# A change to a kernel

A Trainium2 kernel in Tile for eight cores. Each change is traced through the code before it is run; then its result is given, and at the end why.

## The reference

~~~python
import numpy as np
import jax
import jax.numpy as jnp
def _softmax(x, axis=-1):
    return jax.nn.softmax(x, axis=axis)
def _gelu(x):
    return jax.nn.gelu(x, approximate=True)
def _silu(x):
    return jax.nn.silu(x)
def _sigmoid(x):
    return jax.nn.sigmoid(x)
def _layernorm(x, axis=-1, eps=1e-05):
    m = jnp.mean(x, axis=axis, keepdims=True)
    v = jnp.var(x, axis=axis, keepdims=True)
    return (x - m) / jnp.sqrt(v + eps)
def _scatter_add(tgt, idx, src, axis=0):
    return tgt.at[idx].add(src)
def _segment_sum(src, seg, n):
    return jax.ops.segment_sum(src, seg, n)
kernel_name = 'mk_seq_postln_d1_jaxref_r4_426656'
def setup_float32(seed: int=0):
    np.random.seed(seed)
    _w = jnp.asarray
    def _L0_attn_setup():
        import jax, jax.numpy as jnp
        import numpy as np
        from jax import lax
        H = 16
        MB = 16
        LR = 1.0
        ROPE_BASE = 10000.0
        LN_EPS = 1e-05
        def _rotate_half(u):
            u1, u2 = jnp.split(u, 2, axis=-1)
            return jnp.concatenate([-u2, u1], axis=-1)
        key = jax.random.key(0)
        ks = jax.random.split(key, 4)
        B, S, D = (4, 1024, 512)
        x = jax.random.normal(ks[0], (B, S, D), dtype=jnp.float32)
        scale = 1.0 / np.sqrt(D)
        Wk = jax.random.normal(ks[1], (D, D), dtype=jnp.float32) * scale
        Wv = jax.random.normal(ks[2], (D, D), dtype=jnp.float32) * scale
        Wo = jax.random.normal(ks[3], (D, D), dtype=jnp.float32) * scale
        ln_gamma = jnp.ones((D,), dtype=jnp.float32)
        ln_beta = jnp.zeros((D,), dtype=jnp.float32)
        return {'x': x, 'Wk': Wk, 'Wv': Wv, 'Wo': Wo, 'ln_gamma': ln_gamma, 'ln_beta': ln_beta}
    _L0_attn_in = _L0_attn_setup()
    def _L0_ffn_setup():
        import jax, jax.numpy as jnp
        import numpy as np
        H = 512
        E = 8
        TOPK = 2
        I_MOE = 256
        I_SH = 1024
        def _silu_and_mul(gu):
            g, u = jnp.split(gu, 2, axis=-1)
            return jax.nn.silu(g) * u
        key = jax.random.key(0)
        ks = jax.random.split(key, 6)
        s = lambda *sh: 1.0 / np.sqrt(sh[-2])
        hidden_states = jax.random.normal(ks[0], (2, 256, H), dtype=jnp.float32)
        w_gate = jax.random.normal(ks[1], (H, E), dtype=jnp.float32) * (1.0 / np.sqrt(H))
        w_gate_up = jax.random.normal(ks[2], (E, H, 2 * I_MOE), dtype=jnp.float32) * (1.0 / np.sqrt(H))
        w_down = jax.random.normal(ks[3], (E, I_MOE, H), dtype=jnp.float32) * (1.0 / np.sqrt(I_MOE))
        w_sh_gate_up = jax.random.normal(ks[4], (H, 2 * I_SH), dtype=jnp.float32) * (1.0 / np.sqrt(H))
        w_sh_down = jax.random.normal(ks[5], (I_SH, H), dtype=jnp.float32) * (1.0 / np.sqrt(I_SH))
        return {'hidden_states': hidden_states, 'w_gate': w_gate, 'w_gate_up': w_gate_up, 'w_down': w_down, 'w_sh_gate_up': w_sh_gate_up, 'w_sh_down': w_sh_down}
    _L0_ffn_in = _L0_ffn_setup()
    _d = {'L0_attn_x': _L0_attn_in['x'], 'L0_attn_Wk': _L0_attn_in['Wk'], 'L0_attn_Wv': _L0_attn_in['Wv'], 'L0_attn_Wo': _L0_attn_in['Wo'], 'L0_attn_ln_gamma': _L0_attn_in['ln_gamma'], 'L0_attn_ln_beta': _L0_attn_in['ln_beta'], 'L0_ffn_w_gate': _L0_ffn_in['w_gate'], 'L0_ffn_w_gate_up': _L0_ffn_in['w_gate_up'], 'L0_ffn_w_down': _L0_ffn_in['w_down'], 'L0_ffn_w_sh_gate_up': _L0_ffn_in['w_sh_gate_up'], 'L0_ffn_w_sh_down': _L0_ffn_in['w_sh_down']}
    _x0 = _d['L0_attn_x']
    _d['L0_attn_x'] = jax.random.normal(jax.random.fold_in(jax.random.key(0), 1), (4, 512, 512), dtype=_x0.dtype)
    del _x0
    return _d
def reference_float32(L0_attn_x, L0_attn_Wk, L0_attn_Wv, L0_attn_Wo, L0_attn_ln_gamma, L0_attn_ln_beta, L0_ffn_w_gate, L0_ffn_w_gate_up, L0_ffn_w_down, L0_ffn_w_sh_gate_up, L0_ffn_w_sh_down):
    def _L0_attn_ref(x, Wk, Wv, Wo, ln_gamma, ln_beta):
        import jax, jax.numpy as jnp
        import numpy as np
        from jax import lax
        H = 16
        MB = 16
        LR = 1.0
        ROPE_BASE = 10000.0
        LN_EPS = 1e-05
        def _rotate_half(u):
            u1, u2 = jnp.split(u, 2, axis=-1)
            return jnp.concatenate([-u2, u1], axis=-1)
        B, S, Dm = x.shape
        Dh = Dm // H
        k = (x @ Wk.T).reshape(B, S, H, Dh).transpose(0, 2, 1, 3)
        v = (x @ Wv.T).reshape(B, S, H, Dh).transpose(0, 2, 1, 3)
        inv_freq = 1.0 / ROPE_BASE ** (jnp.arange(0, Dh, 2, dtype=jnp.float32) / Dh)
        t = jnp.arange(S, dtype=jnp.float32)
        freqs = t[:, None] * inv_freq[None, :]
        emb = jnp.concatenate([freqs, freqs], axis=-1)
        cos, sin = (jnp.cos(emb), jnp.sin(emb))
        k = k * cos + _rotate_half(k) * sin
        nmb = S // MB
        k_c = k.reshape(B, H, nmb, MB, Dh).transpose(2, 0, 1, 3, 4)
        v_c = v.reshape(B, H, nmb, MB, Dh).transpose(2, 0, 1, 3, 4)
        W0 = jnp.broadcast_to(jnp.eye(Dh, dtype=x.dtype), (B, H, Dh, Dh))
        inv_n = 2.0 / (MB * Dh)
        def step(W, kv):
            kc, vc = kv
            z = jnp.einsum('bhsd,bhde->bhse', kc, W)
            grad = jnp.einsum('bhsd,bhse->bhde', kc, (z - vc) * inv_n)
            return (W - LR * grad, z)
        _, zs = lax.scan(step, W0, (k_c, v_c))
        out = zs.transpose(1, 2, 0, 3, 4).reshape(B, H, S, Dh)
        out = out.transpose(0, 2, 1, 3).reshape(B, S, Dm)
        mu = jnp.mean(out, axis=-1, keepdims=True)
        var = jnp.var(out, axis=-1, keepdims=True)
        out = (out - mu) * lax.rsqrt(var + LN_EPS) * ln_gamma + ln_beta
        return out @ Wo.T
    def _L0_ffn_ref(hidden_states, w_gate, w_gate_up, w_down, w_sh_gate_up, w_sh_down):
        import jax, jax.numpy as jnp
        import numpy as np
        H = 512
        E = 8
        TOPK = 2
        I_MOE = 256
        I_SH = 1024
        def _silu_and_mul(gu):
            g, u = jnp.split(gu, 2, axis=-1)
            return jax.nn.silu(g) * u
        orig_shape = hidden_states.shape
        x = hidden_states.reshape(-1, orig_shape[-1])
        router_logits = x @ w_gate
        probs = jax.nn.softmax(router_logits, axis=-1)
        topk_w, topk_ids = jax.lax.top_k(probs, TOPK)
        topk_w = topk_w / jnp.sum(topk_w, axis=-1, keepdims=True)
        combine = jnp.sum(topk_w[..., None] * jax.nn.one_hot(topk_ids, E, dtype=x.dtype), axis=1)
        gu = jnp.einsum('th,ehf->etf', x, w_gate_up)
        act = _silu_and_mul(gu)
        eo = jnp.einsum('eti,eih->eth', act, w_down)
        routed = jnp.einsum('te,eth->th', combine, eo)
        shared = _silu_and_mul(x @ w_sh_gate_up) @ w_sh_down
        return (routed + shared).reshape(orig_shape)
    x = L0_attn_x
    x = _layernorm(x + _L0_attn_ref(x, L0_attn_Wk, L0_attn_Wv, L0_attn_Wo, L0_attn_ln_gamma, L0_attn_ln_beta), axis=-1)
    x = _layernorm(x + _L0_ffn_ref(x, L0_ffn_w_gate, L0_ffn_w_gate_up, L0_ffn_w_down, L0_ffn_w_sh_gate_up, L0_ffn_w_sh_down), axis=-1)
    return x
_drawn_inputs = setup_float32
def setup_float32(seed=0):
    import zlib
    import numpy as np
    out = dict(_drawn_inputs(seed))
    spreads = {'L0_attn_ln_gamma': (1.0, 0.2), 'L0_attn_ln_beta': (0.0, 0.1)}
    factors = {}
    for name, (base, spread) in spreads.items():
        noise = np.random.default_rng([zlib.crc32(name.encode()), seed]).standard_normal(out[name].shape)
        drawn = base * np.exp(spread * noise) if base else spread * noise
        out[name] = jnp.asarray(drawn.astype(out[name].dtype))
    for name, factor in factors.items():
        out[name] = (out[name] * factor).astype(out[name].dtype)
    return out
def setup_inputs():
    return {k: jnp.asarray(v).astype(jnp.bfloat16) for k, v in setup_float32(0).items()}
def reference(**inputs):
    out = reference_float32(**{k: v.astype(jnp.float32) for k, v in inputs.items()})
    return jax.tree.map(lambda v: v.astype(jnp.bfloat16), out)
~~~

## The kernel

This version passes the check below. Parts that the changes do not touch are left out, as marked.

~~~python
import numpy as np
import ml_dtypes
from concourse import mybir, bass
from concourse.libnrt import PhysicalAddress, get_dma_mask_from_physical, logical_to_physical_core_id
BF = mybir.dt.bfloat16
HF = mybir.dt.float16
F32 = mybir.dt.float32
U32 = mybir.dt.uint32
ALU = mybir.AluOpType
ACTF = mybir.ActivationFunctionType
E = mybir.EngineType
ETA = 2.0 / (16 * 32)
EPS = 1e-5
NPRE = 4
WARM = 11
FILL = 10
GRP = [list(range(8))]
def input_shard_spec():
    return {"L0_attn_x": (("core_a", "core_b"), "hbm", None)}
def _tables():
    inv = 1.0 / 10000.0 ** (np.arange(0, 32, 2, dtype=np.float32) / 32)
    t = np.arange(512, dtype=np.float32)
# ... lines 23 to 33 left out
def kernel(tc, ins, outs):
# ... lines 35 to 37 left out
    SP, ACT, DVE, PE, POOL = nc.sync, nc.scalar, nc.vector, nc.tensor, nc.gpsimd
    with tc.tile_pool(name="drm", bufs=1, space=bass.MemoryType.DRAM) as drm, tc.sbuf_pool(name="cst", bufs=1) as cst, tc.sbuf_pool(name="att", bufs=1) as att, \
# ... lines 40 to 42 left out
        x_sb = att.tile([128, 2, 512], BF, name="x_sb")
        w_in = {nm: att.tile([128, 4, 512], BF, name=nm) for nm in ("Wk",)}
        ident = cst.tile([128, 128], BF, name="ident_sb")
        ident_h = cst.tile([128, 128], HF, name="ident_h")
        tab = cst.tile([128, 132], HF, name="tab")
        flag = cst.tile([128, 1], F32, name="flag")
        gam = cst.tile([128, 4], BF, name="gam")
        bet = cst.tile([128, 4], BF, name="bet")
        wgate = cst.tile([128, 4, 8], BF, name="wgate")
        for t in range(2):
            SP.dma_start(out=x_sb[:, t], in_=x_d[t * 128:(t + 1) * 128, :])
        def load_w(nm):
            src = ins["L0_attn_" + nm].rearrange("(o p) d -> p o d", p=128)
            SP.dma_start(out=w_in[nm][:, 0:2], in_=src[:, 0:2])
            SP.dma_start(out=w_in[nm][:, 2:4], in_=src[:, 2:4])
# ... lines 58 to 60 left out
        wT = {nm: att.tile([128, 4, 512], BF, name=nm + "T") for nm in ("Wk", "Wv", "Wo")}
# ... lines 62 to 75 left out
        for n in range(12):
            gus.append(wts.tile([128, 4, 2, 256], BF, name=f"gu{n}"))
            dns.append(wts.tile([128, 2, 512], BF, name=f"dn{n}"))
        def load_ffn(n):
            g, d = gus[n], dns[n]
            if n < 4:
                for k in range(4):
                    wdma.append(SP.dma_start(out=g[:, k], in_=sgu_d[:, n, k]))
                wdma.append(SP.dma_start(out=d[:], in_=sdn_d[:, n]))
            else:
                wdma.append(SP.dma_start(out=g[:].rearrange("p k u f -> p k (u f)"), in_=gu_d[:, n - 4].rearrange("p k u f -> p k (u f)")))
                wdma.append(SP.dma_start(out=d[:], in_=dn_d[:, n - 4]))
        for n in range(NPRE):
            load_ffn(n)
        ngx = [att.tile([128, 4, 4, 128], HF, name=f"ngx{t}") for t in range(2)]
        qx = [att.tile([128, 16, 4, 32], HF, name=f"qx{t}") for t in range(2)]
        edx = [att.tile([128, 3, 4, 128], HF, name=f"edx{t}") for t in range(2)]
        e6x = att.tile([128, 4, 128], HF, name="e6x")
        fx = att.tile([128, 4, 128], HF, name="fx")
        ux = att.tile([128, 4, 128], HF, name="ux")
        abx = att.tile([128, 4, 8, 128], HF, name="abx")
        winx = att.tile([128, 4, 128], HF, name="winx")
        n256 = cst.tile([128, 4, 128], HF, name="n256")
        mones = cst.tile([128, 128], HF, name="mones")
        idm = cst.tile([128, 128], HF, name="idm")
        pm = cst.tile([128, 2], HF, name="pm")
        pmb = cst.tile([128, 1], BF, name="pmb")
        epsc = cst.tile([128, 1], HF, name="epsc")
        cbd = drm.tile([2, 1024], BF, name="cbd")
        cbT = att.tile([8, 2, 128], BF, name="cbT")
        mhalf = cst.tile([128, 1], F32, name="mhalf")
        gam32 = cst.tile([128, 4], F32, name="gam32")
        dum = cst.tile([128, 1], F32, name="dum")
        warm = att.tile([128, 512], BF, name="warm")
        DVE.memset(warm[:], 0.0)
        ioti = cst.tile([128, 128], F32, name="ioti")
        POOL.iota(ioti[:], pattern=[[1, 128]], base=0, channel_multiplier=-1, allow_small_or_imprecise_dtypes=True)
        DVE.memset(dum[:], 0.0)
        ACT.activation(dum[:], dum[:], ACTF.Silu)
        DVE.memset(mhalf[:], -0.5)
        DVE.tensor_scalar(ident[:], ioti[:], 0.0, None, op0=ALU.is_equal)
        DVE.tensor_copy(ident_h[:], ident[:])
        DVE.memset(ngx[0][:], 0.0)
        DVE.memset(ngx[1][:], 0.0)
        DVE.memset(abx[:, 2], 0.0)
        POOL.memset(edx[0][:], 0.0)
        POOL.memset(edx[1][:], 0.0)
        POOL.memset(qx[0][:], 0.0)
        POOL.tensor_scalar(n256[:], ident_h[:].unsqueeze(1).to_broadcast([128, 4, 128]), -256.0, None, op0=ALU.mult)
        POOL.memset(qx[1][:], 0.0)
        POOL.memset(e6x[:], 0.0)
# ... lines 127 to 133 left out
        iot = cst.tile([128, 8], F32, name="iot")
        POOL.iota(iot[:], pattern=[[1, 8]], base=0, channel_multiplier=0, allow_small_or_imprecise_dtypes=True)
        om = cst.tile([128, 1], F32, name="om")
        POOL.tensor_scalar(om[:], m1, -1.0, 1.0, op0=ALU.mult, op1=ALU.add)
        POOL.tensor_scalar(idm[:], ident_h[:], om[:], None, op0=ALU.mult)
        rc = att.tile([128, 4, 32], F32, name="rc")
        wo_sb = att.tile([128, 4, 32], F32, name="wo_sb")
        got0 = wts.tile([128, 8, 512], BF, name="got0")
        got1 = wts.tile([128, 2, 8, 256], BF, name="got1")
        yo = att.tile([128, 2, 2, 256], BF, name="yo")
        pools = {"s": psA}
        def bank(nm, dt=F32, tag="s"):
            return pools[tag].tile([128, 512], dt, name=nm, tag=tag, bufs=4)
        def copy(eng, out, in_):
            if eng is ACT:
                return ACT.copy(out, in_)
            return eng.tensor_copy(out, in_)
        def g4(ap, k=4):
            return ap.rearrange("p (k i) -> p k i", k=k)
        def apart(insts):
            for n1, i1 in enumerate(insts):
                for i0 in insts[:n1]:
                    if i0.ins.engine != i1.ins.engine:
                        tc.declare_no_dep(i1.ins, i0.ins, reason="different quadrants")
# ... lines 158 to 160 left out
        xT = att.tile([128, 4, 256], BF, name="xT")
        for t in range(2):
# ... lines 163 to 165 left out
            copy(DVE if t == 0 else ACT, xT[:, :, t * 128:(t + 1) * 128], g4(p[:]))
        def w_transpose(nm, o, eng):
            p = bank(f"{nm}p{o}", BF, "s")
            for k in range(4):
                PE.transpose(p[:, k * 128:(k + 1) * 128], w_in[nm][:, o, k * 128:(k + 1) * 128], ident[:])
            copy(eng, wT[nm][:, :, o * 128:(o + 1) * 128], g4(p[:]))
        def proj_part(p, nm, t, o):
            for k in range(4):
                PE.matmul(p[:, o * 128:(o + 1) * 128], lhsT=xT[:, k, t * 128:(t + 1) * 128], rhs=wT[nm][:, k, o * 128:(o + 1) * 128], start=(k == 0), stop=(k == 3))
        def proj(nm, t):
            p = bank(f"{nm}ps{t}")
            for k in range(4):
                PE.matmul(p[:], lhsT=xT[:, k, t * 128:(t + 1) * 128], rhs=wT[nm][:, k, :], start=(k == 0), stop=(k == 3))
            return p
        kv = [att.tile([128, 2, 512], HF, name=f"kv{t}") for t in range(2)]
        kT = [att.tile([128, 4, 128], HF, name=f"kT{t}") for t in range(2)]
        def rope(t, src, h0=0, nh=16):
            t1 = wrk.tile([128, 16, 32], HF, name="t1")
            t2 = wrk.tile([128, 16, 2, 16], HF, name="t2")
            cosb = tab[:, t * 64:t * 64 + 32].unsqueeze(1).to_broadcast([128, nh, 32])
            s1 = tab[:, t * 64 + 32:t * 64 + 48].unsqueeze(1).to_broadcast([128, nh, 16])
            s2 = tab[:, t * 64 + 48:t * 64 + 64].unsqueeze(1).to_broadcast([128, nh, 16])
            pv = src.rearrange("p (h a i) -> p h a i", h=nh, a=2)
            DVE.tensor_mul(t2[:, 0:nh, 0], pv[:, :, 1], s1)
            DVE.tensor_mul(t2[:, 0:nh, 1], pv[:, :, 0], s2)
            DVE.tensor_mul(t1[:, 0:nh], src.rearrange("p (h d) -> p h d", h=nh), cosb)
            DVE.tensor_add(kv[t][:, 0, h0 * 32:(h0 + nh) * 32], t1[:, 0:nh].rearrange("p h d -> p (h d)"), t2[:, 0:nh].rearrange("p h a i -> p (h a i)"))
        def kT_tr(t, eng):
            p = bank(f"kTp{t}", HF)
            for g in range(4):
                PE.transpose(p[:, g * 128:(g + 1) * 128], kv[t][:, 0, g * 128:(g + 1) * 128], ident_h[:])
            copy(eng, kT[t][:], g4(p[:]))
        def gram(t):
            gq = gpool.tile([128, 4, 4, 128], F32, name=f"gq{t}", tag="q")
            for g in range(4):
                for j in range(4):
                    kh = kT[t][32 * j:32 * j + 32, g, :]
                    PE.matmul(gq[:, j, g], lhsT=kh, rhs=kh, start=True, stop=True)
            return gq
        def gram_evac(t, gq, engs):
            ii = []
            for a in range(4):
                blk = (slice(32 * a, 32 * a + 16), slice(None), slice(None), slice(32 * a + 16, 32 * a + 32))
                if engs[a] is DVE:
                    ii.append(DVE.tensor_scalar(ngx[t][blk], gq[blk], ETA, None, op0=ALU.mult))
                else:
                    ii.append(ACT.mul(ngx[t][blk], gq[blk], ETA))
            apart(ii)
# ... lines 214 to 218 left out
        kraw = wrk.tile([128, 2, 512], HF, name="kraw", bufs=1)
        kp0 = [bank(f"kp0{i}") for i in range(2)]
        def k0_part(o):
            for k in range(4):
                PE.matmul(kp0[o // 2][:, (o % 2) * 128:(o % 2) * 128 + 128], lhsT=xT[:, k, 0:128], rhs=wT["Wk"][:, k, o * 128:(o + 1) * 128], start=(k == 0), stop=(k == 3))
# ... lines 224 to 235 left out
        bbx = [att.tile([128, 2, 8, 128], HF, name=f"bbx{i}", tag=("Wk", "WkT")[i]) for i in range(2)]
# ... lines 237 to 239 left out
        def v0_part(k):
            PE.matmul(vp0[:], lhsT=xT[:, k, 0:128], rhs=wT["Wv"][:, k, :], start=(k == 0), stop=(k == 3))
# ... lines 242 to 250 left out
        def v1_part(k):
            PE.matmul(vp1[:], lhsT=xT[:, k, 128:256], rhs=wT["Wv"][:, k, :], start=(k == 0), stop=(k == 3))
        v1_part(0)
        v1_part(1)
        p_sb = [att.tile([128, 512], HF, name=f"p_sb{t}") for t in range(2)]
        r_sb = [att.tile([128, 512], HF, name=f"r_sb{t}") for t in range(2)]
        def pq(t, evac=True):
            ps = []
            for hh in range(2):
# ... lines 260 to 268 left out
            return ps
        def pq_out(t, ps, engs=(DVE, ACT)):
            for hh, p in enumerate(ps):
                pv = p[:].rearrange("p (h u d) -> p h u d", u=2, d=32)
                sl = slice(hh * 256, hh * 256 + 256)
                def hd(ap):
                    return ap[:, sl].rearrange("p (h d) -> p h d", d=32)
                if engs[0]:
                    DVE.tensor_sub(hd(p_sb[t]), hd(kv[t][:, 0]), pv[:, :, 0])
                if engs[1]:
                    ACT.copy(hd(r_sb[t]), pv[:, :, 1])
        pq_mm = pq(0, False)
        pq_out(0, pq_mm, (DVE, None))
        gq1 = gram(1)
        v1_part(2)
        v1_part(3)
        gram_evac(1, gq1, (ACT, DVE, DVE, ACT))
        ACT.copy(kv[1][:, 1], vp1[:])
        pq_out(0, pq_mm, (None, ACT))
        gctx.__exit__(None, None, None)
        bctx = tc.psum_pool(name="psB", bufs=1)
        pools["b"] = bctx.__enter__()
        def q_out(t, engs):
            for a in range(4):
                rows = slice(32 * a, 32 * a + 32)
                if engs[a] is None:
                    continue
                engs[a].tensor_sub(qx[t][rows, :, a, :], kv[t][rows, 1, :].rearrange("p (h d) -> p h d", d=32), r_sb[t][rows, :].rearrange("p (h d) -> p h d", d=32))
        def a_mats(t):
            aq = pools["b"].tile([128, 4, 4, 128], F32, name=f"aq{t}", tag="q", bufs=1)
            PE.matmul(aq[:, 0].rearrange("p g i -> p (g i)"), lhsT=ident_h[:], rhs=n256[:].rearrange("p g i -> p (g i)"), start=True, stop=False)
            for a in (1, 2, 3, 0):
                rows = slice(32 * a, 32 * a + 32)
                for g in range(4):
                    gs = slice(g * 128, g * 128 + 128)
                    kk, pp = kv[t][rows, 0, gs], p_sb[t][rows, gs]
                    if a == 0:
                        PE.matmul(aq[:, 0, g], lhsT=kk, rhs=pp, start=False, stop=(g == 3))
                    else:
                        PE.matmul(aq[:, a, g], lhsT=pp, rhs=kk, start=True, stop=True)
            return aq
        def scaled(eng, dst, src, c):
            if eng is ACT:
                return ACT.mul(dst, src, c)
            return eng.tensor_scalar(dst, src, c, None, op0=ALU.mult)
        def quads(dst, src, c, engs):
            ii = []
            for j in range(4):
                q = slice(32 * j, 32 * j + 32)
                ii.append(scaled(engs[j], dst[q, ..., q], src[q, ..., q], c))
            apart(ii)
            return ii
        sa = att.tile([128, 3, 8, 32], HF, name="sa")
        sb = att.tile([128, 4, 8, 32], HF, name="sb")
        bb = att.tile([128, 4, 8, 32], HF, name="bb")
        def a_evac(t, aq, engs, engs0):
            i3 = quads(edx[t][:], aq[:, 1:4], -ETA, engs)
            ii = []
            for j in range(4):
                q = slice(32 * j, 32 * j + 32)
                ii.append(scaled(engs0[j], sa[q, 0, t * 4:t * 4 + 4], aq[q, 0, :, q], -ETA))
            apart(ii)
            for i0 in ii:
                for i1 in i3:
                    if i0.ins.engine != i1.ins.engine:
                        tc.declare_no_dep(i0.ins, i1.ins, reason="different banks")
        bqs = {}
        def b_mats(t):
            p = bank(f"bq{t}", F32, "z" if t else "s")
            for g in range(4):
                for j in range(4):
                    h = g * 4 + j
                    PE.matmul(p[32 * j:32 * j + 32, g * 128:(g + 1) * 128], lhsT=kv[t][:, 0, h * 32:(h + 1) * 32],
                              rhs=qx[t][:, h].rearrange("p a d -> p (a d)"), start=True, stop=True)
            bqs[t] = p
        def b_evac(t):
            v = bqs[t][:].rearrange("p (g a d) -> p a g d", g=4, a=4)
            ACT.mul(sb[:, 0, t * 4:t * 4 + 4], v[:, 0], ETA)
            ACT.mul(bb[:, 1:4, t * 4:t * 4 + 4], v[:, 1:4], ETA)
        def expand(dst, src, engs):
            for j in range(4):
                copy(engs[j], dst[32 * j:32 * j + 32, ..., 32 * j:32 * j + 32], src[32 * j:32 * j + 32])
        pT = att.tile([128, 4, 256], HF, name="pT")
        pT_e = {}
        def pT_tr(t, eng, out=True):
            p = bank(f"pTp{t}", HF, "z")
            for g in range(4):
                PE.transpose(p[:, g * 128:(g + 1) * 128], p_sb[t][:, g * 128:(g + 1) * 128], ident_h[:])
            pT_e[t] = (eng, p)
        def pT_out(t):
            eng, p = pT_e[t]
            copy(eng, pT[:, :, t * 128:(t + 1) * 128], g4(p[:]))
        V4 = (DVE, DVE, DVE, DVE)
        flat = "p g i -> p (g i)"
        def fill(n):
            p = bank("fill")
            for _ in range(n):
                PE.matmul(p[:, 0:256], lhsT=warm[:, 0:128], rhs=warm[:, 0:256], start=True, stop=True)
        aq0 = a_mats(0)
        q_out(0, (POOL, POOL, None, None))
        pq_mm = pq(1, False)
        p6 = bank("aq6")
        a_evac(0, aq0, (DVE, ACT, ACT, ACT), (DVE, DVE, ACT, ACT))
        pq_out(1, pq_mm)
        bwp = bank("bw")
        for k in range(4):
            PE.matmul(bwp[:], lhsT=bet[:, k:k + 1].to_broadcast([128, 128]), rhs=wT["Wo"][:, k, :], start=(k == 0), stop=(k == 3))
        for g in range(4):
            gs = slice(g * 128, g * 128 + 128)
            PE.matmul(p6[:, gs], lhsT=kv[1][64:96, 0, gs], rhs=p_sb[1][64:96, gs], start=True, stop=True)
        q_out(0, (None, None, DVE, DVE))
        q_out(1, (POOL, None, None, None))
        POOL.memset(bbx[1][:], 0.0)
        POOL.memset(abx[:, 3, 0:4], 0.0)
        POOL.memset(winx[:], 0.0)
        aq1 = a_mats(1)
        quads(e6x[:], g4(p6[:]), -ETA, (ACT, ACT, ACT, ACT))
        q_out(1, (None, DVE, None, None))
        b_mats(0)
        a_evac(1, aq1, (DVE, DVE, ACT, ACT), (DVE, ACT, ACT, ACT))
        fill(4)
        pf = bank("fp")
        PE.matmul(pf[:], lhsT=ident_h[:], rhs=edx[1][:, 2].rearrange(flat), start=True, stop=False)
        PE.matmul(pf[:], lhsT=ident_h[:], rhs=edx[1][:, 1].rearrange(flat), start=False, stop=False)
        for g in range(4):
            PE.matmul(pf[:, g * 128:(g + 1) * 128], lhsT=e6x[:, g, :], rhs=edx[1][:, 2, g, :], start=False, stop=(g == 3))
        q_out(1, (None, None, DVE, DVE))
        b_evac(0)
        bctx.__exit__(None, None, None)
        bctx = tc.psum_pool(name="psZ", bufs=1)
        pools["z"] = bctx.__enter__()
        woG = att.tile([128, 4, 512], HF, name="woG", tag="Wv")
        xb = att.tile([128, 2, 512], F32, name="xb", tag="Wo")
        bw = wrk.tile([128, 512], F32, name="bw", bufs=1)
        wom = wrk.tile([128, 512], HF, name="wom", bufs=1)
        def scale(k, eng=DVE):
            if eng is ACT:
                ACT.mul(woG[:, k], wT["Wo"][:, k], gam32[:, k:k + 1])
            else:
                eng.tensor_scalar(woG[:, k], wT["Wo"][:, k], gam32[:, k:k + 1], None, op0=ALU.mult)
        def center(k):
            DVE.tensor_sub(woG[:, k], woG[:, k], wom[:])
        xsT = att.tile([128, 4, 256], HF, name="xsT")
        xpT = att.tile([128, 4, 128], HF, name="xpT")
        def xT_mm(t):
            p = bank(f"xsp{t}")
            for g in range(4):
                for a in range(4):
                    c0 = t * 128 + a * 32
                    PE.matmul(p[:, g * 128 + a * 32:g * 128 + a * 32 + 32], lhsT=(ident_h[:] if a == 0 else abx[:, a - 1, t * 4 + g, :]),
                              rhs=pT[:, g, c0:c0 + 32], start=True, stop=True)
            return p
        s4a = att.tile([128, 4, 32], HF, name="s4a")
        a_ps, b_ps = {}, {}
        def cha(s):
            pa = a_ps[s] = bank(f"cha{s}")
            na = 8 if s < 3 else 4
            PE.matmul(pa[:, 0:na * 32], lhsT=ident_h[:], rhs=sa[:, s - 1, 0:na].rearrange(flat), start=True, stop=False)
            for i in range(na):
                PE.matmul(pa[:, i * 32:i * 32 + 32], lhsT=edx[i // 4][:, s - 1, i % 4, :], rhs=sa[:, s - 1, i], start=False, stop=(i == na - 1))
        def a_out(s):
            ACT.copy(sa[:, s], g4(a_ps[s][:, 0:256], 8)) if s < 3 else ACT.copy(s4a[:], g4(a_ps[s][:, 0:128]))
        def chb(s):
            pb = b_ps[s] = bank(f"chb{s}")
            if s > 1:
                PE.matmul(pb[:, 0:256], lhsT=ident_h[:], rhs=bb[:, s].rearrange(flat), start=True, stop=False)
            PE.matmul(pb[:, 0:256], lhsT=ident_h[:], rhs=sb[:, s - 1].rearrange(flat), start=(s == 1), stop=False)
            for i in range(8):
                PE.matmul(pb[:, i * 32:i * 32 + 32], lhsT=edx[i // 4][:, s - 1, i % 4, :], rhs=sb[:, s - 1, i], start=False, stop=(i == 7 and s > 1))
            if s == 1:
                PE.matmul(pb[:, 0:256], lhsT=ident_h[:], rhs=bb[:, s].rearrange(flat), start=False, stop=True)
        def b_out(s):
            ACT.copy(sb[:, s], g4(b_ps[s][:, 0:256], 8))
        cha(1)
        a_out(1)
        b_mats(1)
        b_evac(1)
        copy(DVE, fx[:], g4(pf[:]))
        pT_tr(0, ACT)
        expand(abx[:, 1, 4:8], sa[:, 1, 4:8], V4)
        expand(abx[:, 0], sa[:, 0], (POOL,) * 4)
        expand(bbx[0][:, 0], sb[:, 0], (POOL,) * 4)
        chb(1)
        pT_out(0)
        b_out(1)
        pu = bank("uup", F32, "z")
        for g in range(4):
            gs = slice(g * 128, g * 128 + 128)
            PE.matmul(pu[:, gs], lhsT=abx[:, 1, 4 + g, :], rhs=ident_h[:], start=(g == 0), stop=False)
        for g in range(4):
            gs = slice(g * 128, g * 128 + 128)
            PE.matmul(pu[:, gs], lhsT=abx[:, 1, 4 + g, :], rhs=fx[:, g, :], start=False, stop=(g == 3))
        expand(abx[:, 1, 0:4], sa[:, 1, 0:4], V4)
        chb(2)
        cha(2)
        copy(DVE, ux[:], g4(pu[:]))
        b_out(2)
        a_out(2)
        pT_tr(1, ACT)
        pT_out(1)
        expand(bbx[0][:, 1], sb[:, 1], V4)
        chb(3)
        cha(3)
        b_out(3)
        a_out(3)
        DVE.tensor_copy(bw[:], bwp[:])
        expand(abx[:, 2], sa[:, 2], V4)
        scale(0)
        scale(3, ACT)
        expand(bbx[1][:, 0], sb[:, 2], (POOL, POOL, POOL, DVE))
        p = bank("wout")
        pv = g4(p[:, 0:128])
        for g in range(4):
            PE.matmul(pv[:, g], lhsT=ux[:, g, :], rhs=s4a[:, g], start=(g == 0), stop=False)
        for g in range(4):
            PE.matmul(pv[:, g], lhsT=ux[:, g, :], rhs=sb[:, 3, g], start=False, stop=(g == 3))
        px1 = xT_mm(1)
        copy(ACT, xpT[:], g4(px1[:]))
        wmp = bank("wmean")
        for k in range(4):
            PE.matmul(wmp[:], lhsT=gam[:, k:k + 1].to_broadcast([128, 128]), rhs=wT["Wo"][:, k, :], start=(k == 0), stop=(k == 3))
        wout_i = DVE.tensor_add(wo_sb[:], pv, sb[:, 3, 4:8])
        npre = len(wdma)
        for n in range(NPRE, 8):
            load_ffn(n)
        for w in wdma[npre:]:
            tc.add_manual_dep(w.ins, wout_i.ins.name, mybir.DependencyInfo(mybir.DependencyClass.Sync, mybir.DependencyReason.DATA), reason="throttle")
        with tc.collective(replica_groups=GRP, shared_outs=[rc[:], got0[:], got1[:]], sems=4) as cc:
# ... lines 497 to 499 left out
                cc.remote_dma(rc[:], wo_sb[:], remote_sem=cc.sems[0], pid=peer.pnc, routing_id=peer.rid,
                              dma_engine_mask=get_dma_mask_from_physical(arm.pa.phys, peer.phys))
            for t in range(2):
                POOL.tensor_add(xb[:, t], x_sb[:, t], bw[:])
            expand(abx[:, 3, 0:4], s4a[:], V4)
            expand(bbx[1][:, 1, 0:4], sb[:, 3, 0:4], V4)
            scale(1)
            scale(2)
            DVE.tensor_scalar(wom[:], wmp[:], 1.0 / 512, None, op0=ALU.mult)
            zb = [[bank(f"zb{t}{hf}", F32, "z") for hf in range(2)] for t in range(2)]
            def zcol(t, g):
                return zb[t][g // 2][:, (g % 2) * 128:(g % 2) * 128 + 128]
            for t in range(2):
                for g in range(4):
                    PE.matmul(zcol(t, g), lhsT=r_sb[t][:, g * 128:(g + 1) * 128], rhs=ident_h[:], start=(g % 2 == 0), stop=False)
            px0 = xT_mm(0)
            copy(ACT, xsT[:, :, 0:128], g4(px0[:]))
            p = bank("xsp")
            for g in range(4):
                PE.matmul(p[:, g * 128:(g + 1) * 128], lhsT=abx[:, 3, g, :], rhs=xpT[:, g, :], start=True, stop=True)
            copy(ACT, xsT[:, :, 128:256], g4(p[:]))
            for t in range(2):
                for g in range(4):
                    for a in range(1, 4):
                        PE.matmul(zcol(t, g)[:, 32 * a:32 * a + 32], lhsT=bbx[(a - 1) // 2][:, (a - 1) % 2, t * 4 + g, :],
                                  rhs=pT[:, g, t * 128 + a * 32:t * 128 + a * 32 + 32], start=False, stop=False)
            for hf in range(2):
                PE.matmul(g4(zb[0][hf][:, 0:256], 2), lhsT=idm[:], rhs=xsT[:, 2 * hf:2 * hf + 2, 0:128], start=False, stop=False)
            for g in range(4):
                PE.matmul(zcol(1, g), lhsT=bbx[1][:, 1, g, :], rhs=xpT[:, g, :], start=False, stop=False)
            for hf in range(2):
                PE.matmul(g4(zb[1][hf][:, 0:256], 2), lhsT=idm[:], rhs=xsT[:, 2 * hf:2 * hf + 2, 128:256], start=False, stop=False)
            cc.wait_inc(cc.sems[0], 16, acquire=[rc[:]])
            for q_, eng in enumerate((DVE, DVE, DVE, ACT)):
                q = slice(32 * q_, 32 * q_ + 32)
                if eng is ACT:
                    ACT.mul(winx[q, :, q], rc[q], m1[q])
                else:
                    DVE.tensor_scalar(winx[q, :, q], rc[q], m1[q], None, op0=ALU.mult)
            center(0)
            center(1)
            zT = att.tile([128, 4, 256], HF, name="zT")
            hs16 = att.tile([128, 2, 512], HF, name="hs16")
            x2T = att.tile([128, 4, 256], HF, name="x2T")
            cbx = att.tile([128, 2, 8, 128], BF, name="cbx", tag="WvT")
            res = [{}, {}]
            def z_mm(t):
                for g in range(4):
                    PE.matmul(zcol(t, g), lhsT=winx[:, g, :], rhs=xsT[:, g, t * 128:(t + 1) * 128], start=False, stop=(g % 2 == 1))
            def rstd(v, a1, a2, nm):
                rs = wrk.tile([128, 1], F32, name=nm)
                POOL.tensor_scalar(rs[:], v, a1, a2, op0=ALU.add, op1=ALU.add)
                POOL.tensor_tensor(rs[:], rs[:], mhalf[:], op=ALU.pow)
                return rs
            def z_out(t):
                zsq = wrk.tile([128, 4, 128], BF, name="zsq")
                for hf in range(2):
                    eng = DVE if t == 0 and hf == 0 else ACT
                    copy(eng, zT[:, 2 * hf:2 * hf + 2, t * 128:(t + 1) * 128], g4(zb[t][hf][:, 0:256], 2))
                    if t == 0:
                        zh = zT[:, 2 * hf:2 * hf + 2, 0:128]
                        if eng is ACT:
                            ACT.activation(zsq[:, 2:4], zh, ACTF.Square)
                        else:
                            DVE.tensor_mul(zsq[:, 0:2], zh, zh)
                res[t]["zsq"] = zsq
            def z_stat(t):
                p = bank(f"zst{t}")
                for k in range(4):
                    PE.matmul(p[:, 0:2], lhsT=zT[:, k, t * 128:(t + 1) * 128], rhs=pm[:], start=(k == 0), stop=False)
                PE.matmul(p[:, 2:3], lhsT=mones[:], rhs=epsc[:], start=False, stop=False)
                for k in range(4):
                    PE.matmul(p[:, 2:3], lhsT=res[t]["zsq"][:, k, :], rhs=pmb[:], start=False, stop=(k == 3))
                res[t]["zst"] = p
            def z_rs(t):
                p = res[t]["zst"]
                rs = wrk.tile([128, 1], F32, name="zrs")
                DVE.tensor_scalar(rs[:], p[:, 0:1], p[:, 1:2], p[:, 2:3], op0=ALU.mult, op1=ALU.add)
                POOL.tensor_tensor(rs[:], rs[:], mhalf[:], op=ALU.pow)
                res[t]["zrs"] = rs
            def wo_mm(t):
                p = bank(f"wops{t}")
                for k in range(4):
                    if k == 1:
                        z_stat(t)
                    PE.matmul(p[:], lhsT=zT[:, k, t * 128:(t + 1) * 128], rhs=woG[:, k, :], start=(k == 0), stop=(k == 3))
                res[t]["wops"] = p
            def hs_stats(t):
                sq = wrk.tile([128, 2, 256], BF, name="sq")
                ss = wrk.tile([128, 4], F32, name="ss")
                mm = wrk.tile([128, 2], F32, name="mm")
                for h in range(2):
                    sl = slice(h * 256, h * 256 + 256)
                    DVE.scalar_tensor_tensor(hs16[:, t, sl], res[t]["wops"][:, sl], res[t]["zrs"][:], xb[:, t, sl], op0=ALU.mult, op1=ALU.add, accum_out=ss[:, 2 + h:3 + h])
                    ACT.activation(sq[:, h], hs16[:, t, sl], ACTF.Square, scale=512 ** -0.5, accum_out=ss[:, h:h + 1])
                DVE.tensor_scalar(mm[:, 0:1], ss[:, 2:3], ss[:, 3:4], -1.0 / 512, op0=ALU.add, op1=ALU.mult)
                DVE.tensor_scalar(mm[:, 1:2], mm[:, 0:1], mm[:, 0:1], -1.0, op0=ALU.mult, op1=ALU.mult)
                DVE.tensor_scalar(mm[:, 1:2], mm[:, 1:2], EPS, None, op0=ALU.add)
                res[t]["mm"] = mm
                res[t]["h"] = rstd(ss[:, 0:1], ss[:, 1:2], mm[:, 1:2], "hrs")
            def x2_diag(t):
                DVE.tensor_scalar(hs16[:, t], hs16[:, t], res[t]["mm"][:, 0:1], None, op0=ALU.add)
                dd = wrk.tile([128, 128], HF, name="dd")
                DVE.tensor_scalar(dd[:], ident_h[:], res[t]["h"][:], None, op0=ALU.mult)
                res[t]["dd"] = dd
            def x2_tr(t):
                ps = [bank(f"x2Tp{t}{hf}") for hf in range(2)]
                dd = res[t]["dd"]
                for hf in range(2):
                    for k in range(2):
                        PE.matmul(ps[hf][:, k * 128:k * 128 + 128], lhsT=hs16[:, t, (hf * 2 + k) * 128:(hf * 2 + k) * 128 + 128], rhs=dd[:], start=True, stop=True)
                for hf in range(2):
                    copy((ACT, DVE)[hf], x2T[:, hf * 2:hf * 2 + 2, t * 128:(t + 1) * 128], g4(ps[hf][:, 0:256], 2))
            def router_a(t):
                p = bank(f"lg{t}")
                for k in range(4):
                    PE.matmul(p[:, 0:8], lhsT=x2T[:, k, t * 128:(t + 1) * 128], rhs=wgate[:, k, :], start=(k == 0), stop=(k == 3))
                lg = wrk.tile([128, 8], F32, name="lg")
                DVE.tensor_copy(lg[:], p[:, 0:8])
                m8 = wrk.tile([128, 8], F32, name="m8")
                i8 = wrk.tile([128, 8], U32, name="i8")
                DVE.max(m8[:], lg[:])
                DVE.max_index(i8[:], m8[:], lg[:])
                if8 = wrk.tile([128, 2], F32, name="if8")
                dl = wrk.tile([128, 1], F32, name="dl")
                DVE.tensor_sub(dl[:], m8[:, 1:2], m8[:, 0:1])
                th = wrk.tile([128, 1], F32, name="th")
# ... lines 627 to 629 left out
            def router_b(t):
                th, if8 = res[t]["r"]
                w12 = wrk.tile([128, 2], F32, name="w12")
                DVE.tensor_scalar(w12[:, 0:1], th[:], -0.5, 0.5, op0=ALU.mult, op1=ALU.add)
                DVE.tensor_scalar(w12[:, 1:2], th[:], 0.5, 0.5, op0=ALU.mult, op1=ALU.add)
                c1 = wrk.tile([128, 8], F32, name="c1")
                c2 = wrk.tile([128, 8], F32, name="c2")
                cb = wrk.tile([128, 8], BF, name="cb")
                DVE.tensor_scalar(c1[:], iot[:], if8[:, 0:1], w12[:, 0:1], op0=ALU.is_equal, op1=ALU.mult)
                DVE.tensor_scalar(c2[:], iot[:], if8[:, 1:2], w12[:, 1:2], op0=ALU.is_equal, op1=ALU.mult)
                DVE.tensor_add(cb[:], c1[:], c2[:])
                res[t]["cb"] = cb
            def router_c(t):
                p = bank(f"cbp{t}")
                PE.matmul(p[0:8, 0:128], lhsT=res[t]["cb"][:], rhs=ident[:], start=True, stop=True)
                ACT.copy(cbT[:, t], p[0:8, 0:128])
                SP.dma_start(out=cbd[t].rearrange("(e i) -> e i", e=8), in_=cbT[:, t])
                SP.dma_start(out=cbx[:, t].rearrange("p e i -> p (e i)"), in_=cbd[t:t + 1, :].to_broadcast([128, 1024]))
# ... lines 648 to 666 left out
            def gate_up(t, n):
# ... lines 668 to 672 left out
                sl = wrk.tile([128, 2, 128], BF, name="sl")
                a = wrk.tile([128, 2, 128], BF, name="ac", bufs=5)
                ACT.activation(sl[:], pv[:, 0], ACTF.Silu)
                DVE.tensor_mul(a[:], pv[:, 1], sl[:])
                if n >= 4:
                    a2 = wrk.tile([128, 2, 128], BF, name="ac2", bufs=5)
                    DVE.tensor_mul(a2[:], a[:], cbx[:, t, n - 4, :].unsqueeze(1).to_broadcast([128, 2, 128]))
                    a = a2
                return a
            def resid(t):
                for ap, sl in acc[t]:
                    PE.matmul(ap, lhsT=res[t]["dd"][:], rhs=hs16[:, t, sl], start=True, stop=False)
            def down(t, n, a):
                for ap, sl in acc[t]:
                    for k in range(2):
                        PE.matmul(ap, lhsT=a[:, k, :], rhs=dns[n][:, k, sl], start=False, stop=(n == 11 and k == 1))
            def finish_a(t):
                stt = wrk.tile([128, 2, 6], F32, name="yst")
                mv = wrk.tile([128, 2], F32, name="ymv")
                m = len(acc[t])
                for i, (ap, sl) in enumerate(acc[t]):
                    DVE.bn_stats(stt[:, i], ap)
                DVE.bn_aggr(mv[:], stt[:, 0:m].rearrange("p m s -> p (m s)"))
                res[t]["ymv"] = mv
                res[t]["yrs"] = rstd(mv[:, 1:2], EPS, 0.0, "yrs")
            def finish_b(t):
                mv, rs = res[t]["ymv"], res[t]["yrs"]
                outp = [yo[:, t, 0], yo[:, t, 1]] if t else [yo[:, t].rearrange("p h i -> p (h i)")]
                if t == 0:
                    DVE.tensor_scalar(outp[0], acc[0][0][0], mv[:, 0:1], rs[:], op0=ALU.subtract, op1=ALU.mult)
                else:
                    for (ap, sl), dst in zip(acc[1], outp):
                        DVE.tensor_scalar(dst, ap, mv[:, 0:1], rs[:], op0=ALU.subtract, op1=ALU.mult)
                for arm in tc.SwitchCoreId([E.Pool], n=128):
                    base = arm.logical - arm.logical % 8
                    r = arm.logical % 8
                    r0 = PhysicalAddress.from_phys(logical_to_physical_core_id(base))
                    for h, src in enumerate(outp):
                        cc.remote_dma(got1[:, h, r] if t else got0[:, r], src, remote_sem=cc.sems[1 + t + h], pid=r0.pnc, routing_id=r0.rid,
                                      dma_engine_mask=get_dma_mask_from_physical(arm.pa.phys, r0.phys))
                    if r == 0:
                        for h in range(len(outp)):
                            cc.wait_inc(cc.sems[1 + t + h], 4 * 16 + 4 * 8, acquire=[got1[:, h] if t else got0[:]])
# ... lines 716 to 758 left out
~~~

## The check

Each version is built for the chip and then run in the instruction-level simulator with its race detector on. The run must end, and the outputs must be finite and agree with the reference within bounds. A version can fail by a data race, a semaphore race, a deadlock, NaN or inf, wrong values, a read of memory that it has not written, or a refusal by the build. The simulator fills memory that was never written with NaN and refuses most reads of bytes that still belong to an earlier tile. Tile gives a tile its slot at its first write; tiles of one tag take their slots in the order in which the code first writes them, while other ready work may be reordered; a deadlock over slots is found when the kernel is built.

## Change 1, to the kernel above

~~~diff
--- before.py
+++ after.py
@@ -103,6 +103,7 @@
         epsc = cst.tile([128, 1], HF, name="epsc")
         cbd = drm.tile([2, 1024], BF, name="cbd")
         cbT = att.tile([8, 2, 128], BF, name="cbT")
+        bg = cst.tile([128, 4, 128], BF, name="bg")
         mhalf = cst.tile([128, 1], F32, name="mhalf")
         gam32 = cst.tile([128, 4], F32, name="gam32")
         dum = cst.tile([128, 1], F32, name="dum")
@@ -283,6 +284,8 @@
         v1_part(2)
         v1_part(3)
         gram_evac(1, gq1, (ACT, DVE, DVE, ACT))
+        DVE.tensor_copy(bg[:, :, 0:64], bet[:].unsqueeze(2).to_broadcast([128, 4, 64]))
+        DVE.tensor_scalar(bg[:, :, 64:128], gam[:].unsqueeze(2).to_broadcast([128, 4, 64]), 1.0 / 512, None, op0=ALU.mult)
         ACT.copy(kv[1][:, 1], vp1[:])
         pq_out(0, pq_mm, (None, ACT))
         gctx.__exit__(None, None, None)
@@ -347,17 +350,12 @@
             ACT.mul(bb[:, 1:4, t * 4:t * 4 + 4], v[:, 1:4], ETA)
         def expand(dst, src, engs):
             for j in range(4):
+                if engs[j] is None:
+                    continue
                 copy(engs[j], dst[32 * j:32 * j + 32, ..., 32 * j:32 * j + 32], src[32 * j:32 * j + 32])
         pT = att.tile([128, 4, 256], HF, name="pT")
-        pT_e = {}
-        def pT_tr(t, eng, out=True):
-            p = bank(f"pTp{t}", HF, "z")
-            for g in range(4):
-                PE.transpose(p[:, g * 128:(g + 1) * 128], p_sb[t][:, g * 128:(g + 1) * 128], ident_h[:])
-            pT_e[t] = (eng, p)
         def pT_out(t):
-            eng, p = pT_e[t]
-            copy(eng, pT[:, :, t * 128:(t + 1) * 128], g4(p[:]))
+            ACT.copy(pT[:, :, t * 128:(t + 1) * 128], g4(pTp[:, t]))
         V4 = (DVE, DVE, DVE, DVE)
         flat = "p g i -> p (g i)"
         def fill(n):
@@ -372,7 +370,7 @@
         pq_out(1, pq_mm)
         bwp = bank("bw")
         for k in range(4):
-            PE.matmul(bwp[:], lhsT=bet[:, k:k + 1].to_broadcast([128, 128]), rhs=wT["Wo"][:, k, :], start=(k == 0), stop=(k == 3))
+            PE.matmul(bwp[:], lhsT=bg[:, k], rhs=wT["Wo"][:, k, :], start=(k == 0), stop=(k == 3))
         for g in range(4):
             gs = slice(g * 128, g * 128 + 128)
             PE.matmul(p6[:, gs], lhsT=kv[1][64:96, 0, gs], rhs=p_sb[1][64:96, gs], start=True, stop=True)
@@ -386,20 +384,18 @@
         q_out(1, (None, DVE, None, None))
         b_mats(0)
         a_evac(1, aq1, (DVE, DVE, ACT, ACT), (DVE, ACT, ACT, ACT))
-        fill(4)
-        pf = bank("fp")
-        PE.matmul(pf[:], lhsT=ident_h[:], rhs=edx[1][:, 2].rearrange(flat), start=True, stop=False)
-        PE.matmul(pf[:], lhsT=ident_h[:], rhs=edx[1][:, 1].rearrange(flat), start=False, stop=False)
-        for g in range(4):
-            PE.matmul(pf[:, g * 128:(g + 1) * 128], lhsT=e6x[:, g, :], rhs=edx[1][:, 2, g, :], start=False, stop=(g == 3))
-        q_out(1, (None, None, DVE, DVE))
+        pTp = pools["s"].tile([128, 2, 512], HF, name="pTp", tag="s", bufs=4)
+        for t in range(2):
+            for g in range(4):
+                PE.transpose(pTp[:, t, g * 128:(g + 1) * 128], p_sb[t][:, g * 128:(g + 1) * 128], ident_h[:])
+        fill(3)
         b_evac(0)
         bctx.__exit__(None, None, None)
         bctx = tc.psum_pool(name="psZ", bufs=1)
         pools["z"] = bctx.__enter__()
         woG = att.tile([128, 4, 512], HF, name="woG", tag="Wv")
         xb = att.tile([128, 2, 512], F32, name="xb", tag="Wo")
-        bw = wrk.tile([128, 512], F32, name="bw", bufs=1)
+        bw = wrk.tile([128, 512], HF, name="bw", bufs=1)
         wom = wrk.tile([128, 512], HF, name="wom", bufs=1)
         def scale(k, eng=DVE):
             if eng is ACT:
@@ -443,39 +439,43 @@
         a_out(1)
         b_mats(1)
         b_evac(1)
-        copy(DVE, fx[:], g4(pf[:]))
-        pT_tr(0, ACT)
-        expand(abx[:, 1, 4:8], sa[:, 1, 4:8], V4)
+        DVE.tensor_copy(wom[:], bwp[:])
+        pf = bank("fp", F32, "z")
+        PE.matmul(pf[:], lhsT=ident_h[:], rhs=edx[1][:, 2].rearrange(flat), start=True, stop=False)
+        PE.matmul(pf[:], lhsT=ident_h[:], rhs=edx[1][:, 1].rearrange(flat), start=False, stop=False)
+        for g in range(4):
+            PE.matmul(pf[:, g * 128:(g + 1) * 128], lhsT=e6x[:, g, :], rhs=edx[1][:, 2, g, :], start=False, stop=(g == 3))
+        q_out(1, (None, None, DVE, DVE))
+        expand(abx[:, 1], sa[:, 1], V4)
         expand(abx[:, 0], sa[:, 0], (POOL,) * 4)
         expand(bbx[0][:, 0], sb[:, 0], (POOL,) * 4)
         chb(1)
         pT_out(0)
+        copy(DVE, fx[:], g4(pf[:]))
         b_out(1)
+        pT_out(1)
         pu = bank("uup", F32, "z")
         for g in range(4):
             gs = slice(g * 128, g * 128 + 128)
             PE.matmul(pu[:, gs], lhsT=abx[:, 1, 4 + g, :], rhs=ident_h[:], start=(g == 0), stop=False)
+        chb(2)
         for g in range(4):
             gs = slice(g * 128, g * 128 + 128)
             PE.matmul(pu[:, gs], lhsT=abx[:, 1, 4 + g, :], rhs=fx[:, g, :], start=False, stop=(g == 3))
-        expand(abx[:, 1, 0:4], sa[:, 1, 0:4], V4)
-        chb(2)
         cha(2)
+        expand(bbx[0][:, 1], sb[:, 1], V4)
         copy(DVE, ux[:], g4(pu[:]))
         b_out(2)
         a_out(2)
-        pT_tr(1, ACT)
-        pT_out(1)
-        expand(bbx[0][:, 1], sb[:, 1], V4)
         chb(3)
         cha(3)
         b_out(3)
         a_out(3)
-        DVE.tensor_copy(bw[:], bwp[:])
         expand(abx[:, 2], sa[:, 2], V4)
-        scale(0)
+        DVE.tensor_copy(bw[0:64], wom[0:64])
+        DVE.tensor_copy(bw[64:128], wom[0:64])
         scale(3, ACT)
-        expand(bbx[1][:, 0], sb[:, 2], (POOL, POOL, POOL, DVE))
+        expand(bbx[1][:, 0], sb[:, 2], (POOL, POOL, POOL, None))
         p = bank("wout")
         pv = g4(p[:, 0:128])
         for g in range(4):
@@ -484,9 +484,6 @@
             PE.matmul(pv[:, g], lhsT=ux[:, g, :], rhs=sb[:, 3, g], start=False, stop=(g == 3))
         px1 = xT_mm(1)
         copy(ACT, xpT[:], g4(px1[:]))
-        wmp = bank("wmean")
-        for k in range(4):
-            PE.matmul(wmp[:], lhsT=gam[:, k:k + 1].to_broadcast([128, 128]), rhs=wT["Wo"][:, k, :], start=(k == 0), stop=(k == 3))
         wout_i = DVE.tensor_add(wo_sb[:], pv, sb[:, 3, 4:8])
         npre = len(wdma)
         for n in range(NPRE, 8):
@@ -503,9 +500,10 @@
                 POOL.tensor_add(xb[:, t], x_sb[:, t], bw[:])
             expand(abx[:, 3, 0:4], s4a[:], V4)
             expand(bbx[1][:, 1, 0:4], sb[:, 3, 0:4], V4)
+            expand(bbx[1][:, 0], sb[:, 2], (None, None, None, DVE))
+            DVE.tensor_copy(wom[0:64], wom[64:128])
+            scale(0)
             scale(1)
-            scale(2)
-            DVE.tensor_scalar(wom[:], wmp[:], 1.0 / 512, None, op0=ALU.mult)
             zb = [[bank(f"zb{t}{hf}", F32, "z") for hf in range(2)] for t in range(2)]
             def zcol(t, g):
                 return zb[t][g // 2][:, (g % 2) * 128:(g % 2) * 128 + 128]
@@ -536,6 +534,7 @@
                     ACT.mul(winx[q, :, q], rc[q], m1[q])
                 else:
                     DVE.tensor_scalar(winx[q, :, q], rc[q], m1[q], None, op0=ALU.mult)
+            scale(2, ACT)
             center(0)
             center(1)
             zT = att.tile([128, 4, 256], HF, name="zT")
@@ -546,9 +545,9 @@
             def z_mm(t):
                 for g in range(4):
                     PE.matmul(zcol(t, g), lhsT=winx[:, g, :], rhs=xsT[:, g, t * 128:(t + 1) * 128], start=False, stop=(g % 2 == 1))
-            def rstd(v, a1, a2, nm):
+            def rstd(v, nm):
                 rs = wrk.tile([128, 1], F32, name=nm)
-                POOL.tensor_scalar(rs[:], v, a1, a2, op0=ALU.add, op1=ALU.add)
+                DVE.tensor_scalar(rs[:], v, EPS, None, op0=ALU.add)
                 POOL.tensor_tensor(rs[:], rs[:], mhalf[:], op=ALU.pow)
                 return rs
             def z_out(t):
@@ -594,9 +593,11 @@
                     ACT.activation(sq[:, h], hs16[:, t, sl], ACTF.Square, scale=512 ** -0.5, accum_out=ss[:, h:h + 1])
                 DVE.tensor_scalar(mm[:, 0:1], ss[:, 2:3], ss[:, 3:4], -1.0 / 512, op0=ALU.add, op1=ALU.mult)
                 DVE.tensor_scalar(mm[:, 1:2], mm[:, 0:1], mm[:, 0:1], -1.0, op0=ALU.mult, op1=ALU.mult)
-                DVE.tensor_scalar(mm[:, 1:2], mm[:, 1:2], EPS, None, op0=ALU.add)
-                res[t]["mm"] = mm
-                res[t]["h"] = rstd(ss[:, 0:1], ss[:, 1:2], mm[:, 1:2], "hrs")
+                DVE.tensor_scalar(mm[:, 1:2], mm[:, 1:2], EPS, ss[:, 0:1], op0=ALU.add, op1=ALU.add)
+                rs = wrk.tile([128, 1], F32, name="hrs")
+                DVE.tensor_scalar(rs[:], ss[:, 1:2], mm[:, 1:2], None, op0=ALU.add)
+                POOL.tensor_tensor(rs[:], rs[:], mhalf[:], op=ALU.pow)
+                res[t]["mm"], res[t]["h"] = mm, rs
             def x2_diag(t):
                 DVE.tensor_scalar(hs16[:, t], hs16[:, t], res[t]["mm"][:, 0:1], None, op0=ALU.add)
                 dd = wrk.tile([128, 128], HF, name="dd")
@@ -694,7 +695,7 @@
                     DVE.bn_stats(stt[:, i], ap)
                 DVE.bn_aggr(mv[:], stt[:, 0:m].rearrange("p m s -> p (m s)"))
                 res[t]["ymv"] = mv
-                res[t]["yrs"] = rstd(mv[:, 1:2], EPS, 0.0, "yrs")
+                res[t]["yrs"] = rstd(mv[:, 1:2], "yrs")
             def finish_b(t):
                 mv, rs = res[t]["ymv"], res[t]["yrs"]
                 outp = [yo[:, t, 0], yo[:, t, 1]] if t else [yo[:, t].rearrange("p h i -> p (h i)")]
~~~

### Trace

1. The diff in order.
- New tile `bg` [128,4,128] BF in `cst`.
- Two DVE writes fill `bg` from `bet` and `gam`, after `gram_evac(1, ...)`.
- `expand` skips None engines.
- `pT_tr` goes; `pT_out` reads a shared `pTp` on ACT.
- The `bwp` matmuls take `bg[:, k]` as lhsT.
- `fill(4)`, the `pf` block and `q_out(1, (None, None, DVE, DVE))` leave their place; `pTp` (tag "s") with eight transposes, and `fill(3)`, stand there.
- `bw` becomes HF.
- After `b_evac(1)`: `wom` is copied from `bwp`, `pf` is built in tag "z", the removed `q_out(1, ...)` is put back, and `abx[:, 1]` is expanded whole.
- `fx`, `pT_out(1)`, `chb(2)` and the `bbx[0][:, 1]` expansion move.
- `bw` is copied from `wom` in two halves; quadrant 3 of `bbx[1][:, 0]` moves later.
- `wmp` goes; `wom[0:64]` is refilled from `wom[64:128]`; `scale(0)` and `scale(2, ACT)` move.
- `rstd` and the `hs_stats` chain are rewritten.

2. `bg` and `bwp`. For each k, columns 0–63 hold `bet` and columns 64–127 hold `gam`/512, together all 128 columns. The division is by a power of two, so BF loses nothing. With lhsT `bg[:, k]` [128,128], output rows 0–63 are beta·Wo and rows 64–127 are the gamma mean, already scaled as `wmp` was by `1.0 / 512`. The loads of `bet` and `gam` are in left-out lines. The old matmuls read the same two tiles, so the new question is only of order, and Tile tracks DVE write to PE read.

3. `wom` and `bw`. `DVE.tensor_copy(wom[:], bwp[:])` writes 128 rows. Then `bw[0:64]` and `bw[64:128]` both read `wom[0:64]`, giving beta on every partition. Afterwards `wom[0:64]` is overwritten from `wom[64:128]`, giving the mean on every partition. Can the overwrite precede the `bw` reads? Program order puts it later, and Tile records the write-after-read. Each copy has a single SBUF input, so the two-input quadrant hazard of the Trainium skill's VectorE page does not arise. `center(0)` comes after the overwrite. The HF `bw` is read by `POOL.tensor_add` into F32 `xb`; both operands are in SBUF.

4. PSUM slots of tag "s" (4). `pq` is partly left out; two banks for it are inferred from `for hh in range(2)`. Then `bwp` and `p6` fill the four. `bq0` and `pTp` can take the `pq` banks once `pq_out(1, ...)` has read them, and `fill` can take that of `p6` after `quads(e6x...)`. Now `bwp` is held to the `wom` copy and `pTp` to `pT_out(1)`, which leaves two for `cha1` and `chb1`. `cha1` can have the `fill` bank, which has no reader, and `chb1` that of `bq0` after `b_evac(0)`. `pT_out(1)` follows `b_out(1)` on ACT, and that needs only `chb1`. If `fill` had to have the slot of `bwp`, the `wom` copy would still release it: that copy needs only the `bwp` matmuls and earlier DVE work. No cycle closes.

5. `pTp` size and use. [128,2,512] HF is 2·512·2 = 2048 bytes, one bank. Each transpose writes 128 fp16 at offsets 0, 256, …, 1792 bytes: even, aligned runs, as the PSUM page asks of 2-byte transposes. All 1024 columns are written before `pT_out` reads. `p_sb[1]` is written by `pq_out(1, pq_mm)` earlier.

6. Tag "z" (4): `bq1`, `pf`, `uup`, then four `zb`. `bq1` is read by `b_evac(1)`, `pf` by the `fx` copy, `uup` by the `ux` copy, all before the `zb` matmuls. The fourth slot and the three released ones serve them. `pf` reads `edx[1]` and `e6x`, written by `a_evac(1, ...)` and `quads` earlier.

7. The moved `q_out(1, (None, None, DVE, DVE))`. It writes, for a = 2 and 3, `qx[1][rows, :, a, :]`: rows 64–95 with a = 2, rows 96–127 with a = 3. Who reads `qx[1]`? `b_mats(1)`: `rhs=qx[t][:, h].rearrange("p a d -> p (a d)")`, all 128 partitions and all four a, for h = 0 … 15. The order after the change is `cha(1)`, `a_out(1)`, `b_mats(1)`, `b_evac(1)`, the `wom` copy, the six `pf` matmul calls, and only then this `q_out`. Does another call write those blocks? The remaining ones for t = 1 are `(POOL, None, None, None)`, giving a = 0, and `(None, DVE, None, None)`, giving a = 1. None writes a = 2 or 3.

8. What does the read deliver? `POOL.memset(qx[1][:], 0.0)` wrote the whole tile, so the bytes are zero, not NaN and not unwritten. Might the scheduler lift the writes above the matmuls? Tile tracks dependencies in the order traced: the reads come first, so the later writes are ordered after them as write-after-read. There is no race, and no schedule yields the intended order.

9. Run by hand. At h = 0, g = 0, j = 0, the output `p[0:32, 0:128]` has columns a·32…a·32+31. Columns 0–63 get K·q for row groups 0 and 1. Columns 64–127 multiply `kv[1]` by a column block that is zero on every partition (its own rows unfilled, the others zero by design), giving 0. The same holds at h = 7 (g = 1, j = 3) and h = 15. `b_evac(1)` then writes `bb[:, 2:4, 4:8]` = 0. No later printed line reads `qx[1]`, so the correction never enters.

10. Follow the zeros. `chb(2)` adds `bb[:, 2]`; its columns for i = 4–7 lack their term, so `sb[:, 2, 4:8]` is wrong. It reaches `bbx[1][:, 0, 4:8]`, used for a = 3 of t = 1. `chb(3)` adds a zero `bb[:, 3]` and builds on the wrong `sb[:, 2]`, so `sb[:, 3, 4:8]` is wrong. `wout_i = DVE.tensor_add(wo_sb[:], pv, sb[:, 3, 4:8])` sends it to the peer as the incoming state. Thus the last 32 tokens of t = 1 lose one update, and a core that uses `rc` starts from a state lacking two updates of 32 tokens.

11. Size. ETA = 1/256. For k and v near unit size an entry of one update is about sqrt(32)/256 = 0.022, and through 32 dimensions about 0.12 in z. z itself shrinks as the scan contracts W, and `z_rs` normalises it, so relative errors of ten percent or more arise over many tokens, and routing choices can flip. Everything stays finite.

12. Remaining moves. `fx` is copied before the second `pu` loop, and `abx[:, 1]` is expanded before `pu`. Its source `sa[:, 1]` has all 8 entries from `cha(1)` (na = 8). The late quadrant 3 of `bbx[1][:, 0]` precedes the a = 3 `zcol` matmuls. `scale(0)` precedes `center(0)`; `center(2)` is in left-out lines.

13. Statistics. `mm[:, 1]` becomes −mean² + EPS + ss0, and `hrs` adds ss1: the same sum. `rstd` adds EPS on DVE, then takes the power on POOL. All operands are in SBUF.

14. Weighing: slots, banks, the `wom` halves and the statistics close. The finding of steps 7–11 holds on every schedule: `b_mats(1)` multiplies zeros where `q_out(1, ...)` should already have written. The forecast is a run that ends with finite but wrong outputs; the only doubt is the width of the bounds.

Verdict before the run: it gives wrong values (chance of passing: 4 in 100).

### Result

The version gave wrong values.

~~~text
AssertionError: relative error 2.251727e-01 > 2e-2
assert 0.22517265063260739 < 0.02
~~~

## Trying a fix

Step 7 found it: `q_out(1, (None, None, DVE, DVE))` now follows `b_mats(1)`. The relative error 2.251727e-01 against 2e-2 is finite, as steps 8 and 10 lead one to expect. The repair must put those two writes ahead of that read; directly before it keeps every other move.

~~~diff
--- before.py
+++ after.py
@@ -438,4 +438,5 @@
         cha(1)
         a_out(1)
+        q_out(1, (None, None, DVE, DVE))
         b_mats(1)
         b_evac(1)
@@ -446,5 +447,4 @@
         for g in range(4):
             PE.matmul(pf[:, g * 128:(g + 1) * 128], lhsT=e6x[:, g, :], rhs=edx[1][:, 2, g, :], start=False, stop=(g == 3))
-        q_out(1, (None, None, DVE, DVE))
         expand(abx[:, 1], sa[:, 1], V4)
         expand(abx[:, 0], sa[:, 0], (POOL,) * 4)
~~~

With the two writes traced first, `b_mats(1)` depends on all four blocks of `qx[1]`. The moved subtractions need only `kv[1]`, `r_sb[1]` and the earlier memset, so they wait for no bank and add no slot cycle. Their two inputs start in one quadrant. The failing version ran to its comparison, so the build and slots held; what remains is a second numeric fault hidden in the statistics or the `wom` halves, which recount correctly. Chance of passing: 92 in 100.

The patched version passed the check.

The pass confirms that the order of these two writes and `b_mats(1)` was the fault under this check; the patched version was not run on a chip. The patch cures it by restoring a true write-before-read. It gives up only this call's place behind `pf`, so both subtractions again precede the matmuls of `b_mats(1)`. The call's place before the change, ahead of `b_evac(0)`, also stands before that read and would serve too.

## Why change 1 failed

The rule comes from Tile's dependency tracking: a read gets what was written before it in program order, and a later write waits for that read. Before the change the call stood ahead of `b_evac(0)`, and so ahead of `b_mats(1)`; that place alone protected the read. The same instruction order on a chip would also read those zeros (not run).

The trace in hindsight. The forecast was right, by the real cause. Step 7 decided it, by listing the writers of `qx[1]` against the position of `b_mats(1)`; steps 8 to 10 carry it through correctly, and the figures in step 11 (1/256, 0.022, 0.12) recount.

Step 3 is false in "Each copy has a single SBUF input": `DVE.tensor_copy(wom[:], bwp[:])` reads PSUM and has no SBUF input. Its conclusion stands.

Step 4 inferred two `pq` banks from partly printed lines; step 2 left the loads of `bet` and `gam` unseen; the routing flips of step 11 are a guess. The result settles the doubt about the width of the bounds. The patched version keeps the other edits and passes, so together the slots, `wom` and the statistics hold under this check; none of them was run alone.

To carry over. When a change moves a call that fills part of a tile cleared earlier, list the writers of each block and check that every write whose value a read needs stands before that read; under Tile, the memset turns a late write into silent zeros.
